# A change to a kernel

A Trainium2 kernel in Tile for eight cores. Each change is traced through the code before it is run; then its result is given, and at the end why.

## The inputs

From the reference program:

~~~python
kernel_name = 'mk_vit_tower_d1_tok_img768_r4_924ded'
~~~

The reference program's inputs, by name, type and shape, before any split over the cores:

~~~text
x: bfloat16 [8, 3, 128, 128]
L0_tok_gamma: bfloat16 [3840]
L0_tok_beta: bfloat16 [3840]
L0_tok_W: bfloat16 [3840, 192]
L0_tok_b: bfloat16 [192]
L0_attn_W_in: bfloat16 [902, 192]
L0_attn_conv_w: bfloat16 [512, 1, 4]
L0_attn_conv_b: bfloat16 [512]
L0_attn_dt_bias: bfloat16 [6]
L0_attn_A_log: bfloat16 [6]
L0_attn_D_param: bfloat16 [6]
L0_attn_norm_w: bfloat16 [384]
L0_attn_W_out: bfloat16 [192, 384]
L0_ffn_Ws: bfloat16 [192, 9]
L0_ffn_bs: bfloat16 [9]
L0_ffn_W1: bfloat16 [9, 192, 768]
L0_ffn_b1: bfloat16 [9, 768]
L0_ffn_W2: bfloat16 [9, 768, 192]
L0_ffn_b2: bfloat16 [9, 192]
~~~

## The kernel

This version passes the check below.

~~~python
from concourse import mybir, bass
import contextlib
F32 = mybir.dt.float32
BF = mybir.dt.bfloat16
U32 = mybir.dt.uint32
AF = mybir.ActivationFunctionType
OP = mybir.AluOpType
AX = mybir.AxisListType
ET = mybir.EngineType
def input_shard_spec():
    return {"x": (("core_a", "core_b", "hbm"), None, None, None)}
def bc(ap, axis, n):
    a = ap.unsqueeze(axis)
    shape = list(a.shape)
    shape[axis] = n
    return a.broadcast_to(shape)
def kernel(tc, ins, outs):
    nc = tc.nc
    ins = {k: v[tuple([slice(None)] * len(v.shape))] for k, v in ins.items()}
    x = ins["x"]
    out = outs[0][:, :, :]
    EPS = 1e-5
    es = contextlib.ExitStack()
    with es:
        cp = es.enter_context(tc.sbuf_pool(name="const", bufs=1))
        wk = es.enter_context(tc.sbuf_pool(name="work", bufs=1))
        ps = es.enter_context(tc.psum_pool(name="ps", bufs=1))
        es.enter_context(tc.manual_schedule(engines={ET.PE, ET.Activation, ET.SP, ET.DVE, ET.Pool}))
        mm, act, dve, pool, sp_q = nc.tensor.matmul, nc.scalar, nc.vector, nc.gpsimd, nc.sync
        def sb(shape, dt, name, p=wk):
            return p.tile(shape, dt, name=name)
        def zero(eng, ap2d):
            eng.memset(ap2d.bitcast(U32), 0)
        pa = ps.tile([128, 512], F32, name="pa")
        pb = ps.tile([128, 512], F32, name="pb")
        pc = ps.tile([128, 512], F32, name="pc")
        pd = ps.tile([128, 512], F32, name="pd")
        px_pool = contextlib.ExitStack()
        pxp = px_pool.enter_context(tc.psum_pool(name="pxp", bufs=1))
        pX = pxp.tile([128, 4, 2, 256], F32, name="pX")
        Xa = sb([128, 3, 3, 128], BF, "Xa")
        Xb = sb([128, 2, 3, 128], BF, "Xb")
        Wz = sb([128, 3, 192], BF, "Wz", cp)
        Wx = sb([128, 4, 192], BF, "Wx", cp)
        cwr = sb([128, 2048], BF, "cwr", cp)
        cwB = sb([128, 4, 512], BF, "cwB", cp)
        WxT0 = sb([128, 512], BF, "WxT0", cp)
        WxT1 = sb([64, 512], BF, "WxT1", cp)
        Wt = sb([128, 30, 192], BF, "Wt", cp)
        gb = sb([128, 2, 30], BF, "gb", cp)
        Wo = sb([128, 384], BF, "Wo", cp)
        Wo2 = sb([64, 384], BF, "Wo2", cp)
        w1a = sb([128, 9, 768], BF, "w1a", cp)
        w1b = sb([65, 9, 768], BF, "w1b", cp)
        w2 = sb([128, 9, 6, 192], BF, "w2", cp)
        Wdt = sb([6, 192], BF, "Wdt", cp)
        trow = sb([66, 192], BF, "trow", cp)
        WcT0 = sb([128, 4, 512], BF, "WcT0", cp)
        WcT1 = sb([65, 4, 512], BF, "WcT1", cp)
        WzT0 = sb([128, 384], BF, "WzT0", cp)
        WzT1 = sb([65, 384], BF, "WzT1", cp)
        WdtT0 = sb([128, 6], BF, "WdtT0", cp)
        WdtT1 = sb([65, 6], BF, "WdtT1", cp)
        Alog = sb([128, 6], BF, "Alog", cp)
        Dp = sb([128, 6], BF, "Dp", cp)
        nw = sb([128, 384], BF, "nw", cp)
        Ws0 = sb([128, 9], BF, "Ws0", cp)
        Ws1 = sb([65, 9], BF, "Ws1", cp)
        b2 = sb([9, 192], BF, "b2", cp)
        Win = ins["L0_attn_W_in"]
        W1, W2 = ins["L0_ffn_W1"], ins["L0_ffn_W2"]
        KC = [0, 6, 12, 18, 23, 27, 30]
        def tokrows(t, width, c0, cn):
            return bass.AP(t.tensor, t.offset + c0, [[30 * width, 8], [240 * width, 16], [1, cn]])
        xh = x[0].rearrange("c h w -> h c w")
        zz = sb([128, 512], BF, "zz", cp)
        ones = sb([128, 132], BF, "ones", cp)
        zero(dve, zz[:])
        dve.memset(ones[:], 1.0)
        dve.memset(Xa[:, 1, :, 0:1], 0.0)
        dve.memset(Xa[:, 2, :, 127:128], 0.0)
        sp_q.dma_start(out=Xa[:, 0], in_=xh)
        act.preload_act_table_set("natural_log_exp_and_others")
        act.dma_start(out=cwr[0:128:32, :], in_=ins["L0_attn_conv_w"].rearrange("c o k -> o (c k)").broadcast_to([4, 2048]))
        for i in range(6):
            if i == 0:
                sp_q.dma_start(out=Wx[:], in_=Win[384:896, :].rearrange("(p j) m -> p j m", j=4))
            sp_q.dma_start(out=Wt[:, KC[i]:KC[i + 1], :], in_=tokrows(ins["L0_tok_W"], 192, KC[i] * 192, (KC[i + 1] - KC[i]) * 192))
        sp_q.dma_start(out=Wz[:], in_=Win[0:384, :].rearrange("(p j) m -> p j m", j=3))
        sp_q.dma_start(out=Wo[:], in_=ins["L0_attn_W_out"][0:128, :])
        sp_q.dma_start(out=Wo2[:], in_=ins["L0_attn_W_out"][128:192, :])
        for e0 in range(0, 9, 3):
            sp_q.dma_start(out=w1a[:, e0:e0 + 3, :], in_=W1[e0:e0 + 3, 0:128, :].rearrange("e d f -> d e f"))
            sp_q.dma_start(out=w1b[0:64, e0:e0 + 3, :], in_=W1[e0:e0 + 3, 128:192, :].rearrange("e d f -> d e f"))
            if e0 == 0:
                sp_q.dma_start(out=Ws0[:], in_=ins["L0_ffn_Ws"][0:128, :])
                sp_q.dma_start(out=Ws1[0:64, :], in_=ins["L0_ffn_Ws"][128:192, :])
                sp_q.dma_start(out=Ws1[64:65, :], in_=ins["L0_ffn_bs"].unsqueeze(0))
                sp_q.dma_start(out=b2[:], in_=ins["L0_ffn_b2"])
                sp_q.dma_start(out=w1b[64:65, :, :], in_=ins["L0_ffn_b1"].unsqueeze(0))
        for e in range(9):
            sp_q.dma_start(out=w2[:, e].rearrange("p (a i) d -> p a (i d)", i=2), in_=W2[e].rearrange("(a p i) d -> p a (i d)", a=3, i=2))
        act.dma_start(out=gb[:, 0], in_=tokrows(ins["L0_tok_gamma"], 1, 0, 30))
        act.dma_start(out=gb[:, 1], in_=tokrows(ins["L0_tok_beta"], 1, 0, 30))
        dve.memset(trow[64:66, :], 0.0)
        Xq = sb([128, 3, 128], BF, "Xq")
        def asel(o, i, pattern, base, cm, cmp, fill=0.0):
            pool.affine_select(out=o, in_=i, pattern=pattern, base=base, channel_multiplier=cm, compare_op=cmp, fill=fill)
        def warm(n, N=512, o=None):
            for _ in range(n):
                mm((pc if o is None else o)[:, 0:N], lhsT=zz[:, 0:128], rhs=zz[:, 0:N], start=True, stop=True)
        warm(4)
        warm(1, 256)
        def taps(k, o):
            mm(o[:], lhsT=ones[32 * k:32 * k + 1, 0:128], rhs=cwr[32 * k:32 * k + 1, k:2048:4], start=True, stop=True, tile_position=(32 * k, 0))
        identP = sb([128, 132], BF, "identP", cp)
        ident = identP[:, 2:130]
        xG = sb([128, 30, 64], BF, "xG")
        onef = sb([128, 8], F32, "onef", cp)
        mk = sb([128, 2, 8], F32, "mk", cp)
        mkb = sb([128, 2, 8], BF, "mkb", cp)
        mt = sb([128, 2, 8], F32, "mt", cp)
        own = mk[:, 1]
        pool.memset(onef[:], 1.0)
        asel(identP[:], ones[:], [[-1, 132]], 2, 1, OP.is_equal)
        for d, o in enumerate([pc, pd]):
            mm(o[:, 0:384], lhsT=identP[:, 1 + 2 * d:129 + 2 * d], rhs=Xa[:, 0].rearrange("p c w -> p (c w)"), start=True, stop=True)
        act.copy(Xb[:, 0].rearrange("p c w -> p (c w)"), pc[:, 0:384])
        asel(own, onef[:], [[-16, 8]], 0, 1, OP.is_ge)
        asel(own, own, [[16, 8]], 15, -1, OP.is_ge)
        asel(mt[:, 0], onef[:], [[-16, 8]], 1, 1, OP.is_ge)
        asel(mt[:, 0], mt[:, 0], [[16, 8]], 14, -1, OP.is_ge)
        asel(mt[:, 1], onef[:], [[-16, 8]], -1, 1, OP.is_ge)
        asel(mt[:, 1], mt[:, 1], [[16, 8]], 16, -1, OP.is_ge)
        pool.memset(xG[:].bitcast(U32)[:, :, 1:32], 0)
        pool.dma_start(out=Wdt[:], in_=Win[896:902, :])
        pool.dma_start(out=trow[65:66, :], in_=ins["L0_tok_b"].unsqueeze(0))
        pool.dma_start(out=WdtT1[64:65, :], in_=ins["L0_attn_dt_bias"].unsqueeze(0))
        pool.dma_start(out=WcT1[64:65, :, :], in_=bc(ins["L0_attn_conv_b"].unsqueeze(0), 1, 4))
        pool.dma_start(out=Alog[:], in_=ins["L0_attn_A_log"].partition_broadcast(128))
        pool.dma_start(out=nw[:], in_=ins["L0_attn_norm_w"].partition_broadcast(128))
        pool.dma_start(out=Dp[:], in_=ins["L0_attn_D_param"].partition_broadcast(128))
        uT0 = sb([128, 67], BF, "uT0")
        uT1 = sb([65, 67], BF, "uT1")
        vT0 = sb([128, 64], BF, "vT0")
        vT1 = sb([65, 64], BF, "vT1")
        pool.memset(uT0[:, 0:3], 0.0)
        pool.memset(uT1[0:64, 0:3], 0.0)
        pool.memset(uT1[64:65, :], 0.25)
        zero(pool, WzT1[64:65, :])
        pool.memset(vT1[64:65, :], 1.0)
        J = sb([128, 32], BF, "J", cp)
        T = sb([128, 2, 240], BF, "T", cp)
        zero(dve, T[:].rearrange("p a m -> p (a m)"))
        onec = sb([128, 1], F32, "onec", cp)
        epst = sb([64, 1], F32, "epst", cp)
        st = sb([64, 2], BF, "st")
        xT = sb([128, 30, 64], BF, "xT")
        dve.memset(onec[:], 1.0)
        dve.memset(epst[:], EPS)
        dve.tensor_tensor(J[:], ident[:, 0:32], ident[:, 32:64], OP.add)
        dve.tensor_tensor(J[:], J[:], ident[:, 64:96], OP.add)
        dve.tensor_tensor(T[:, :, 112:128], J[:].rearrange("p (a h) -> p a h", a=2), ident[:, 96:128].rearrange("p (a h) -> p a h", a=2), OP.add)
        dve.tensor_copy(Xa[:, 1, :, 1:128], Xa[:, 0, :, 0:127])
        dve.tensor_copy(Xa[:, 2, :, 0:127], Xa[:, 0, :, 1:128])
        dve.tensor_tensor(Xq[:], Xa[:, 0], Xa[:, 0], OP.mult)
        dve.tensor_tensor(mkb[:, 1], mt[:, 0], mt[:, 1], OP.add)
        dve.tensor_copy(mkb[:, 0], own)
        dve.tensor_tensor(mk[:, 0], own, mkb[:, 1], OP.add)
        dve.tensor_copy(Xb[:, 1].rearrange("p c w -> p (c w)"), pd[:, 0:384])
        def patch(X, c0, n, a):
            ps0 = X[:].ap[0][0]
            for i in range(2):
                for c in range(4):
                    for g in range(4):
                        bb = X[32 * g:32 * g + 32, 0, 0, 0:1]
                        mov = bass.AP(bb.tensor, bb.offset + 4 * c + 2 * i, [[ps0, 32], [128, n], [1, 2], [16, 8]])
                        mm(pX[32 * c:32 * c + 32, g, a, c0 * 16:(c0 + n) * 16], lhsT=T[32 * g:32 * g + 32, a, 112 - 16 * i:144 - 16 * i], rhs=mov, start=(i == 0), stop=(i == 1), tile_position=(32 * g, 32 * c))
        pS = pX[:, 0, :, 240:256].rearrange("p d (f t) -> p d f t", f=2)
        Lk = sb([128, 2, 2, 8, 8], F32, "Lk")
        patch(Xa, 0, 9, 0)
        patch(Xa, 0, 9, 1)
        act.copy(xG[:, :, 0:2], gb[:].rearrange("p t k -> p k t"))
        pxt0 = pa[:, 0:256].bitcast(BF)
        pxt1 = pc[0:64, 0:256].bitcast(BF)
        for j in range(4):
            nc.tensor.transpose(pxt0[:, j * 128:(j + 1) * 128], Wx[:, j, 0:128], ident)
        act.copy(WxT0[:].rearrange("m (p j) -> m j p", j=4), pxt0.rearrange("m (j p) -> m j p", j=4))
        patch(Xb, 9, 6, 0)
        patch(Xb, 9, 6, 1)
        for d, src in enumerate([Xa[:, 0], Xq[:]]):
            for c in range(3):
                mm(pS[:, d].rearrange("p f t -> p (f t)"), lhsT=src[:, c, :], rhs=mkb[:].rearrange("p f t -> p (f t)"), start=(c == 0), stop=(c == 2))
        for j in range(4):
            nc.tensor.transpose(pxt1[:, j * 128:(j + 1) * 128], Wx[:, j, 128:192], ident)
        act.copy(WxT1[:].rearrange("m (p j) -> m j p", j=4), pxt1.rearrange("m (j p) -> m j p", j=4))
        taps(1, pd)
        act.copy(cwB[:, 1], pd[:])
        e2 = sb([64, 1], F32, "e2")
        nmu = sb([64, 1], F32, "nmu")
        nvar = sb([64, 1], F32, "nvar")
        lnv = sb([64, 1], F32, "lnv")
        rstd0 = sb([64, 1], F32, "rstd0")
        ev0 = sb([64, 1], F32, "ev0")
        pXv = pX[:].rearrange("p g a c -> p (g a) c")[:, :, 0:240].rearrange("p r (k b w) -> p b k r w", b=2, w=8)
        P = pa[0:64, 256:448]
        def evac(k0, k1):
            if k0 < 15 < k1:
                evac(k0, 15)
                evac(15, k1)
                return
            b = k0 // 15
            o = xT[:, k0:k1, 0:64].rearrange("p k (r w) -> p k r w", w=8)
            dve.tensor_tensor(o, pXv[:, b, k0 - b * 15:k1 - b * 15], bc(bc(gb[:, 0, k0:k1], 2, 8), 3, 8), OP.mult)
        def gm(k):
            mm(pb[64:128, 0:192], lhsT=xG[:, k, :], rhs=Wt[:, k, :], start=(k == 0), stop=(k == 29))
        def pmm(c):
            for k in range(KC[c], KC[c + 1]):
                if k + 3 < 30:
                    gm(k + 3)
                mm(P, lhsT=xT[:, k, 0:64], rhs=Wt[:, k, :], start=(k == 0), stop=False)
        pst = pd[:, 128:160].bitcast(BF)
        stT = sb([66, 64], BF, "stT")
        gbw = sb([66, 192], BF, "gbw")
        for k in range(3):
            gm(k)
        evac(0, 3)
        evac(3, KC[1])
        evac(KC[1], KC[2])
        for d in range(2):
            dve.tensor_tensor(Lk[:, d], bc(pS[:, d], 3, 8), bc(mk[:], 2, 8), OP.mult)
        evac(KC[2], KC[3])
        pool.tensor_tensor(WcT1[0:64, 1], WxT1[:], cwB[0:64, 1], OP.mult)
        pmm(0)
        pmm(1)
        for d in range(2):
            for f in range(2):
                mm(pd[0:64, d:d + 1], lhsT=Lk[:, d, f].rearrange("p a b -> p (a b)"), rhs=onec[:], start=(f == 0), stop=(f == 1))
        pmm(2)
        U = sb([128, 64], BF, "U", cp)
        Ls = sb([128, 64], BF, "Ls", cp)
        expA = sb([128, 3], F32, "expA")
        UA = sb([128, 3, 64], F32, "UA", cp)
        DI = sb([128, 3, 64], BF, "DI", cp)
        for r in range(2):
            hf = slice(r * 64, r * 64 + 64)
            asel(U[hf], ones[hf, 0:64], [[1, 64]], 0, -1, OP.is_ge)
            asel(Ls[hf], ones[hf, 0:64], [[-1, 64]], 0, 1, OP.is_gt)
        evac(KC[3], KC[4])
        evac(KC[4], KC[5])
        evac(KC[5], KC[6])
        px_pool.close()
        ps2 = es.enter_context(tc.psum_pool(name="ps2", bufs=1))
        put = ps2.tile([128, 512], F32, name="put")
        junk = ps2.tile([128, 512], F32, name="junk")
        pe_ = ps2.tile([128, 512], F32, name="pe_")
        pf_ = ps2.tile([128, 512], F32, name="pf_")
        pmm(3)
        taps(0, junk)
        taps(2, pe_)
        taps(3, pf_)
        dve.tensor_scalar(nmu[:], pd[0:64, 0:1], -1.0 / 3840, None, OP.mult)
        dve.tensor_scalar(e2[:], pd[0:64, 1:2], 1.0 / 3840, EPS, OP.mult, OP.add)
        dve.tensor_scalar(st[:, 0:1], pd[0:64, 0:1], -1.0 / 3840, None, OP.mult)
        dve.scalar_tensor_tensor(nvar[:], nmu[:], nmu[:], e2[:], OP.mult, OP.subtract)
        act.activation(lnv[:], nvar[:], AF.Ln, scale=-1.0)
        act.activation(st[:, 1:2], lnv[:], AF.Exp, scale=0.5)
        act.activation(rstd0[:], lnv[:], AF.Exp, scale=-0.5)
        dve.tensor_tensor(WcT0[:, 1], WxT0[:], cwB[:, 1], OP.mult)
        dve.tensor_copy(cwB[:, 0], junk[:])
        act.copy(cwB[:, 2], pe_[:])
        act.copy(cwB[:, 3], pf_[:])
        pool.tensor_tensor(WcT1[0:64, 0], WxT1[:], cwB[0:64, 0], OP.mult)
        pool.tensor_tensor(WcT1[0:64, 2], WxT1[:], cwB[0:64, 2], OP.mult)
        dve.tensor_scalar(ev0[:], nvar[:], -EPS, None, OP.mult)
        for r in range(2):
            hf = slice(r * 64, r * 64 + 64)
            act.activation(expA[hf], Alog[hf, r:6:2], AF.Exp)
        pool.tensor_scalar(WdtT1[64:65, :], WdtT1[64:65, :], 4.0, None, OP.mult)
        pool.tensor_scalar(expA[:], expA[:], -1.0, None, OP.mult)
        pool.tensor_tensor(UA[:], bc(expA[:], 2, 64), bc(U[:], 1, 3), OP.mult)
        pool.tensor_tensor(Wo[:], Wo[:], nw[:], OP.mult)
        pmm(4)
        nc.tensor.transpose(pst[64:66, :], st[:], ident[0:64, 0:64], tile_position=(0, 64))
        dve.tensor_copy(stT[64:66, :], pst[64:66, :])
        pmm(5)
        dve.tensor_tensor(gbw[64:66, :], pb[64:66, 0:192], trow[64:66, :], OP.add)
        dve.tensor_tensor(WcT0[:, 0], WxT0[:], cwB[:, 0], OP.mult)
        pzt0 = pd[:, 0:192].bitcast(BF)
        pzt1 = pc[0:64, 256:448].bitcast(BF)
        for j in range(3):
            nc.tensor.transpose(pzt1[:, j * 128:(j + 1) * 128], Wz[:, j, 128:192], ident[:])
        mm(P, lhsT=stT[64:66, :], rhs=gbw[64:66, :], start=False, stop=True)
        halves = [slice(0, 64), slice(64, 128)]
        bn = sb([64, 6], F32, "bn")
        mv = sb([64, 2], F32, "mv")
        l1 = sb([64, 1], F32, "l1")
        r1 = sb([64, 1], F32, "r1")
        u = sb([64, 192], BF, "u")
        dr1 = sb([64, 64], BF, "dr1")
        h0 = sb([64, 192], F32, "h0")
        dve.bn_stats(bn[:], P)
        dve.bn_aggr(mv[:], bn[:])
        for j in range(3):
            nc.tensor.transpose(pzt0[:, j * 128:(j + 1) * 128], Wz[:, j, 0:128], ident[:])
        pwd = pd[:, 256:288].bitcast(BF)
        nc.tensor.transpose(pwd[:, 0:6], Wdt[:, 0:128], ident[0:6, 0:6])
        nc.tensor.transpose(pwd[0:64, 8:14], Wdt[:, 128:192], ident[0:6, 0:6])
        warm(3, 512, pe_)
        act.copy(WzT1[0:64, :].rearrange("m (p j) -> m j p", j=3), pzt1.rearrange("m (j p) -> m j p", j=3))
        act.activation(l1[:], mv[:, 1:2], AF.Ln, bias=ev0[:])
        act.activation(r1[:], l1[:], AF.Exp, scale=-0.5)
        act.activation(h0[:], P, AF.Copy, scale=rstd0[:])
        dve.tensor_scalar(u[:], P, mv[:, 0:1], None, OP.subtract)
        dve.tensor_copy(WdtT0[:], pwd[:, 0:6])
        dve.tensor_copy(WdtT1[0:64, :], pwd[0:64, 8:14])
        dve.tensor_scalar(dr1[:], ident[0:64, 0:64], r1[:], None, OP.mult)
        mm(put[:, 0:64], lhsT=u[:, 0:128], rhs=dr1[:], start=True, stop=True)
        mm(junk[0:64, 64:128], lhsT=u[:, 128:192], rhs=dr1[:], start=True, stop=True)
        warm(1, 512, pe_)
        act.copy(uT0[:, 3:67], put[:, 0:64])
        act.copy(uT1[0:64, 3:67], junk[0:64, 64:128])
        dve.tensor_tensor(WcT0[:, 2], WxT0[:], cwB[:, 2], OP.mult)
        dve.tensor_tensor(WcT0[:, 3], WxT0[:], cwB[:, 3], OP.mult)
        dve.tensor_tensor(WcT1[0:64, 3], WxT1[:], cwB[0:64, 3], OP.mult)
        act.copy(WzT0[:].rearrange("m (p j) -> m j p", j=3), pzt0.rearrange("m (j p) -> m j p", j=3))
        U0 = uT0[:, 3:67]
        U1 = uT1[:, 3:67]
        pdt = put[:, 64:67]
        pBC = pf_[:, 0:64]
        px = pc[:, 0:192]
        pz = pb[:, 256:448]
        pseg = junk[:, 128:320]
        pG = pf_[:, 128:192]
        def pairs(o, terms, first=True, last=True):
            for i, (l, w) in enumerate(terms):
                for r in range(2):
                    mm(o[halves[r]], lhsT=l, rhs=w(r), start=(first and i == 0), stop=(last and i == len(terms) - 1))
        pairs(pdt, [(U0, lambda r: WdtT0[:, r:6:2]), (U1, lambda r: WdtT1[:, r:6:2])])
        def xw(k, wc):
            return lambda r: wc[:, k, 0:384].rearrange("p (h two c) -> p two h c", two=2, c=64)[:, r]
        for k in range(4):
            mm(pBC, lhsT=WcT0[:, k, 384:512], rhs=uT0[:, k:k + 64], start=(k == 0), stop=False)
        for k in range(4):
            mm(pBC, lhsT=WcT1[:, k, 384:512], rhs=uT1[:, k:k + 64], start=False, stop=(k == 3))
        for j in range(3):
            mm(pb[:, 256 + j * 64:320 + j * 64], lhsT=WzT0[:, j * 128:(j + 1) * 128], rhs=U0, start=True, stop=False)
            mm(pb[:, 256 + j * 64:320 + j * 64], lhsT=WzT1[:, j * 128:(j + 1) * 128], rhs=U1, start=False, stop=True)
        pairs(px, [(uT0[:, k:k + 64], xw(k, WcT0)) for k in range(4)], last=False)
        pairs(px, [(uT1[:, k:k + 64], xw(k, WcT1)) for k in range(4)], first=False)
        dta = sb([128, 3], F32, "dta")
        dte = sb([128, 3], F32, "dte")
        dtl = sb([128, 3], F32, "dtl")
        dt = sb([128, 3], F32, "dt")
        rA = sb([128, 3, 64], BF, "rA")
        Udt = sb([128, 3, 64], F32, "Udt")
        def sig(src, n, name):
            e = sb([128, n], F32, name)
            dve.tensor_scalar(e[:], src, -1.0, 60.0, OP.mult, OP.min)
            return e
        def ex(e):
            act.activation(e[:], e[:], AF.Exp)
        def ln1(e):
            act.activation(e[:], e[:], AF.Ln, bias=1.0)
        def exn(e):
            act.activation(e[:], e[:], AF.Exp, scale=-1.0)
        E = sb([128, 3, 64], BF, "E")
        WoT = sb([128, 3, 192], BF, "WoT", cp)
        BC = sb([64, 2, 64], BF, "BC")
        xs = sb([128, 3, 64], BF, "xs")
        Gu = sb([128, 3, 64], BF, "Gu")
        M = sb([128, 3, 64], BF, "M")
        sz = sb([128, 192], BF, "sz")
        act.activation(dta[:], pdt, AF.Abs)
        act.activation(dte[:], dta[:], AF.Exp, scale=-1.0)
        act.activation(dtl[:], dte[:], AF.Ln, bias=1.0)
        sBC = sig(pBC, 64, "sBC")
        szg = sig(pz, 192, "szg")
        dve.scalar_tensor_tensor(dt[:], pdt, 0.0, dtl[:], OP.max, OP.add)
        ex(sBC)
        dve.tensor_tensor(rA[:], bc(dt[:], 2, 64), UA[:], OP.mult)
        pool.tensor_tensor(Udt[:], bc(dt[:], 2, 64), bc(U[:], 1, 3), OP.mult)
        pool.tensor_tensor(Wo2[:], Wo2[:], nw[0:64, :], OP.mult)
        for r in range(2):
            hf = slice(r * 64, r * 64 + 64)
            asel(DI[hf], bc(Dp[hf, r:6:2], 2, 64), [[0, 3], [-1, 64]], 0, 1, OP.is_equal)
        m0 = sb([64, 1], F32, "m0")
        v0e = sb([64, 1], F32, "v0e")
        r0q = sb([64, 1], F32, "r0q")
        pool.tensor_tensor(m0[:], mv[:, 0:1], rstd0[:], OP.mult)
        pool.tensor_tensor(r0q[:], rstd0[:], rstd0[:], OP.mult)
        pool.tensor_tensor(v0e[:], mv[:, 1:2], r0q[:], OP.mult)
        pool.tensor_scalar(v0e[:], v0e[:], EPS, None, OP.add)
        h0c = sb([64, 192], F32, "h0c")
        pool.tensor_scalar(h0c[:], h0[:], m0[:], None, OP.subtract)
        hTs = [sb([128, 448], BF, f"hT{i}") for i in range(9)]
        for t in hTs:
            pool.memset(t[:, 384:448], 0.0)
        I2 = sb([128, 64], BF, "I2", cp)
        for r in range(2):
            pool.tensor_copy(I2[r * 64:r * 64 + 64, :], ident[r * 64:r * 64 + 64, r * 64:r * 64 + 64])
        iota9 = sb([128, 9], F32, "iota9", cp)
        pool.iota(iota9[:], [[1, 9]], base=0, channel_multiplier=0, allow_small_or_imprecise_dtypes=True)
        warm(1, 512, pe_)
        for r in range(2):
            mm(pseg[halves[r]], lhsT=Ls[halves[r]], rhs=rA[halves[r]].rearrange("p h l -> p (h l)"), start=True, stop=True)
        warm(1, 256, pe_)
        ln1(sBC)
        sx = sig(px, 192, "sx")
        ex(szg)
        exn(sBC)
        ln1(szg)
        ex(sx)
        act.activation(E[:].rearrange("p h l -> p (h l)"), pseg, AF.Exp)
        ln1(sx)
        dve.tensor_tensor(BC[:, 0], sBC[0:64, :], pBC[0:64], OP.mult)
        dve.tensor_tensor(BC[:, 1], sBC[64:128, :], pBC[64:128], OP.mult)
        for r in range(2):
            mm(pG[halves[r]], lhsT=BC[:, 0], rhs=BC[:, 1], start=True, stop=True)
        pot = pd[:].bitcast(BF)
        for j in range(3):
            nc.tensor.transpose(pot[:, j * 192:j * 192 + 128], Wo[:, j * 128:(j + 1) * 128], ident[:])
        for j in range(3):
            nc.tensor.transpose(pot[:, j * 192 + 128:j * 192 + 192], Wo2[:, j * 128:(j + 1) * 128], ident[0:64, 0:64])
        warm(2, 512, pe_)
        exn(sx)
        exn(szg)
        act.copy(WoT[:], pot[:, 0:576].rearrange("p (j d) -> p j d", j=3))
        dve.tensor_tensor(Gu[:], bc(pG, 1, 3), Udt[:], OP.mult)
        dve.tensor_tensor(M[:], E[:], Gu[:], OP.mult)
        dve.tensor_tensor(xs[:].rearrange("p h c -> p (h c)"), sx[:], px, OP.mult)
        dve.tensor_tensor(sz[:], szg[:], pz, OP.mult)
        py = pf_[:, 256:448]
        for j in range(3):
            for i, w in enumerate([DI, M]):
                for r in range(2):
                    mm(pf_[halves[r], 256 + j * 64:320 + j * 64], lhsT=xs[halves[r], j, :], rhs=w[halves[r], j, :], start=(i == 0), stop=(i == 1))
        warm(1, 512, pe_)
        gT = sb([128, 3, 64], BF, "gT")
        sq = sb([128, 3, 64], BF, "sq")
        vq = sb([64, 1], F32, "vq")
        rq = sb([64, 1], F32, "rq")
        h1 = sb([64, 192], F32, "h1")
        pO = pe_[0:64, 0:192]
        pq = pa[0:64, 0:1]
        dve.tensor_tensor(gT[:].rearrange("p j t -> p (j t)"), py, sz[:], OP.mult)
        dve.tensor_tensor(sq[:], gT[:], gT[:], OP.mult)
        for j in range(3):
            mm(pO, lhsT=gT[:, j, :], rhs=WoT[:, j, :], start=(j == 0), stop=(j == 2))
        for j in range(3):
            mm(pq, lhsT=sq[:, j, :], rhs=ones[:, 0:1], start=(j == 0), stop=(j == 2))
        bnO = sb([64, 6], F32, "bnO")
        mvO = sb([64, 2], F32, "mvO")
        hO = sb([64, 192], F32, "hO")
        cO = sb([64, 1], F32, "cO")
        c2 = sb([64, 1], F32, "c2")
        ve2 = sb([64, 1], F32, "ve2")
        r2 = sb([64, 1], F32, "r2")
        v = sb([64, 192], BF, "v")
        dr2 = sb([64, 64], BF, "dr2")
        Oc = sb([64, 192], F32, "Oc")
        act.activation(vq[:], pq, AF.Ln, scale=1.0 / 384, bias=epst[:])
        act.activation(rq[:], vq[:], AF.Exp, scale=-0.5)
        dve.bn_stats(bnO[:], pO)
        dve.scalar_tensor_tensor(hO[:], pO, 2.0 / 192, h0c[:], OP.mult, OP.mult, accum_out=cO[:])
        dve.bn_aggr(mvO[:], bnO[:])
        dve.scalar_tensor_tensor(c2[:], mvO[:, 1:2], rq[:], cO[:], OP.mult, OP.add)
        dve.tensor_scalar(Oc[:], pO, mvO[:, 0:1], None, OP.subtract)
        act.activation(ve2[:], c2[:], AF.Ln, scale=rq[:], bias=v0e[:])
        act.activation(r2[:], ve2[:], AF.Exp, scale=-0.5)
        act.preload_act_table_set("gelu_and_others")
        dve.scalar_tensor_tensor(v[:], Oc[:], rq[:], h0c[:], OP.mult, OP.add)
        dve.tensor_scalar(dr2[:], ident[0:64, 0:64], r2[:], None, OP.mult)
        warm(6, 512, pd)
        mm(put[:, 0:64], lhsT=v[:, 0:128], rhs=dr2[:], start=True, stop=True)
        mm(junk[0:64, 0:64], lhsT=v[:, 128:192], rhs=dr2[:], start=True, stop=True)
        dve.tensor_copy(vT0[:], put[:, 0:64])
        dve.tensor_copy(vT1[0:64, :], junk[0:64, 0:64])
        dve.scalar_tensor_tensor(h1[:], pO, rq[:], h0[:], OP.mult, OP.add)
        phs = [pc, pd, pe_, pf_, put, pc, pd, pe_, pf_]
        pos = [pa, pb, junk, pa, pb, pa, put, pc]
        def hid(j):
            return slice((j // 2) * 256 + j % 2, (j // 2) * 256 + 256, 2)
        def w1mm(e):
            ph = phs[e]
            for j in range(6):
                mm(ph[:, j * 64:(j + 1) * 64], lhsT=w1a[:, e, hid(j)], rhs=vT0[:], start=True, stop=False)
                mm(ph[:, j * 64:(j + 1) * 64], lhsT=w1b[:, e, hid(j)], rhs=vT1[:], start=False, stop=True)
        def gelu(e):
            act.activation(hTs[e][:, 0:384], phs[e][:, 0:384], AF.Gelu)
        lg = sb([128, 9], F32, "lg")
        m8 = sb([128, 8], F32, "m8")
        hm = sb([128, 1], F32, "hm")
        ix = sb([128, 8], U32, "ix")
        th = sb([128, 9], F32, "th")
        ixf = sb([128, 1], F32, "ixf")
        den = sb([128, 9], F32, "den")
        rden = sb([128, 9], F32, "rden")
        exs = sb([128, 9], F32, "exs")
        sm = sb([128, 1], F32, "sm")
        pe = sb([128, 1], F32, "pe")
        we = sb([128, 9], F32, "we")
        ope = sb([128, 1], F32, "ope")
        web = sb([64, 9], BF, "web")
        wT = sb([9, 64], BF, "wT")
        osb = sb([64, 192], BF, "osb")
        pl = pa[:, 0:9]
        pwT = junk[0:9, 448:480].bitcast(BF)
        pb2 = junk[0:64, 0:192]
        for r in range(2):
            mm(pl[halves[r]], lhsT=vT0[:], rhs=Ws0[:], start=True, stop=False)
            mm(pl[halves[r]], lhsT=vT1[:], rhs=Ws1[:], start=False, stop=True)
        w1mm(0)
        w1mm(1)
        dve.tensor_copy(lg[:], pl)
        dve.max(m8[:], lg[:])
        dve.tensor_scalar(hm[:], m8[:, 0:1], -0.5, None, OP.mult)
        dve.max_index(ix[:], m8[:], lg[:])
        gelu(0)
        act.activation(th[:], lg[:], AF.Tanh, scale=0.5, bias=hm[:])
        gelu(1)
        for e in range(2, 5):
            w1mm(e)
            gelu(e)
        oh = sb([128, 9], F32, "oh")
        dve.tensor_copy(ixf[:], ix[:, 0:1])
        dve.tensor_scalar(oh[:], iota9[:], ixf[:], None, OP.is_equal)
        dve.tensor_scalar(oh[:, 0:1], oh[:, 0:1], -1.0, None, OP.add)
        dve.tensor_scalar(den[:], th[:], -1.0, 1.0, OP.mult, OP.add)
        dve.reciprocal(rden[:], den[:])
        dve.scalar_tensor_tensor(exs[:], th[:], 1.0, rden[:], OP.add, OP.mult, accum_out=sm[:])
        dve.reciprocal(pe[:], sm[:])
        dve.tensor_scalar(we[:, 0:1], oh[:, 0:1], pe[:], 1.0, OP.mult, OP.add)
        dve.tensor_scalar(we[:, 1:9], oh[:, 1:9], pe[:], None, OP.mult)
        acc2 = [sb([128, 192], F32, f"acc{i}") for i in range(2)]
        accb = [sb([128, 192], BF, f"accb{i}") for i in range(2)]
        tb = [sb([128, 192], BF, f"tb{i}") for i in range(2)]
        th8 = [sb([128, 96], BF, f"th8{i}") for i in range(2)]
        def w2mm(e):
            po = None if e == 8 else pos[e][:, 256:448]
            if e == 8:
                for i in range(2):
                    ph = [pd, pe_][i][:, 256:352]
                    for jj in range(3):
                        for r in range(2):
                            j = 2 * jj + r
                            mm(ph[halves[r]], lhsT=hTs[8][:, j * 64:j * 64 + 64], rhs=w2[:, 8, j, i * 96:i * 96 + 96], start=(jj == 0), stop=(jj == 2))
                    if i == 0:
                        act.activation(th8[0][:], ph, AF.Copy, scale=we[:, 8:9])
                    else:
                        dve.tensor_scalar(th8[1][:], ph, we[:, 8:9], None, OP.mult)
                return
            for jj in range(3):
                for r in range(2):
                    j = 2 * jj + r
                    mm(po[halves[r]], lhsT=hTs[e][:, j * 64:j * 64 + 64], rhs=w2[:, e, j, :], start=(jj == 0), stop=(jj == 2))
            i = e % 2
            if e == 6:
                act.activation(tb[0][:], po, AF.Copy, scale=we[:, e:e + 1])
            elif e == 7:
                dve.tensor_scalar(tb[1][:], po, we[:, e:e + 1], None, OP.mult)
            elif e < 2:
                dve.tensor_scalar(acc2[i][:], po, we[:, e:e + 1], None, OP.mult)
            else:
                dve.scalar_tensor_tensor((accb if e >= 4 else acc2)[i][:], po, we[:, e:e + 1], acc2[i][:], OP.mult, OP.add)
        dve.tensor_copy(web[:], we[0:64, :])
        for w2s, w1s in [((0, 1, 2, 3), (5, 6, 7, 8)), ((4, 5, 6, 7, 8), ())]:
            for f in w2s:
                w2mm(f)
            if w2s[0] == 0:
                nc.tensor.transpose(pwT, web[:], ident[0:64, 0:64])
                dve.tensor_copy(wT[:], pwT)
            for f in w1s:
                w1mm(f)
                gelu(f)
            if w2s[0] == 0:
                mm(pb2, lhsT=wT[:], rhs=b2[:], start=True, stop=False)
        for t in [accb[0], accb[1], tb[0], tb[1]]:
            mm(pb2, lhsT=I2[:], rhs=t[:], start=False, stop=False)
        for i in range(2):
            mm(pb2[:, i * 96:i * 96 + 96], lhsT=I2[:], rhs=th8[i][:], start=False, stop=(i == 1))
        dve.tensor_tensor(osb[:], pb2, h1[:], OP.add)
        every = sb([32, 8, 384], BF, "every")
        with tc.collective(replica_groups=[list(range(8))], shared_outs=[every[:]], sems=1) as cc:
            (recv,) = cc.sems
            inc = cc.remote_dma_broadcast_einops(every[:], osb[:], remote_sem=recv, repeat="R (p i) f -> S p R (i f)", sizes={"i": 2})
            cc.wait_inc(recv, inc, acquire=[every[:]])
        sp_q.dma_start(out=out.rearrange("b (p i) d -> p b (i d)", i=2), in_=every[:])
~~~

## The check

Each version is built for the chip and then run in the instruction-level simulator with its race detector on. The run must end, and the outputs must be finite and agree with the reference within bounds. A version can fail by a data race, a semaphore race, a deadlock, NaN or inf, wrong values, a read of memory that it has not written, or a refusal by the build. The simulator fills memory that was never written with NaN and refuses most reads of bytes that still belong to an earlier tile. Tile gives a tile its slot at its first write; tiles of one tag take their slots in the order in which the code first writes them, while other ready work may be reordered; a deadlock over slots is found when the kernel is built. The race detector takes semaphore waits and drains, with what follows from them, as order. Queue order serves between TensorE's matmuls and transposes, except in the row-tile case below; on another engine it does not order a compute instruction's write after an earlier compute instruction's read, whatever the distance. It also counts as data races, when nothing orders them, two engines on one PSUM bank and 32-partition quadrant, reads included; two matmuls from different row tiles of one tiling mode into one bank and quadrant; and two Pool instructions in which different Q7 cores both read or both write the same 16 partitions, the cores being counted from each operand's start partition. A wait on an engine's compute instruction covers its earlier compute instructions. Most reads of SBUF or PSUM bytes last written under another tensor's name are refused, padding included.

## Change 1, to the kernel above

~~~diff
--- before.py
+++ after.py
@@ -50,8 +50,8 @@
         gb = sb([128, 2, 30], BF, "gb", cp)
         Wo = sb([128, 384], BF, "Wo", cp)
         Wo2 = sb([64, 384], BF, "Wo2", cp)
-        w1a = sb([128, 9, 768], BF, "w1a", cp)
-        w1b = sb([65, 9, 768], BF, "w1b", cp)
+        w1 = sb([128, 5, 3, 768], BF, "w1", cp)
+        B1 = sb([128, 400], BF, "B1", cp)
         w2 = sb([128, 9, 6, 192], BF, "w2", cp)
         Wdt = sb([6, 192], BF, "Wdt", cp)
         trow = sb([66, 192], BF, "trow", cp)
@@ -64,8 +64,7 @@
         Alog = sb([128, 6], BF, "Alog", cp)
         Dp = sb([128, 6], BF, "Dp", cp)
         nw = sb([128, 384], BF, "nw", cp)
-        Ws0 = sb([128, 9], BF, "Ws0", cp)
-        Ws1 = sb([65, 9], BF, "Ws1", cp)
+        Ws = sb([64, 3, 9], BF, "Ws", cp)
         b2 = sb([9, 192], BF, "b2", cp)
         Win = ins["L0_attn_W_in"]
         W1, W2 = ins["L0_ffn_W1"], ins["L0_ffn_W2"]
@@ -76,6 +75,7 @@
         zz = sb([128, 512], BF, "zz", cp)
         ones = sb([128, 132], BF, "ones", cp)
         zero(dve, zz[:])
+        zero(dve, B1[:])
         dve.memset(ones[:], 1.0)
         dve.memset(Xa[:, 1, :, 0:1], 0.0)
         dve.memset(Xa[:, 2, :, 127:128], 0.0)
@@ -89,17 +89,20 @@
         sp_q.dma_start(out=Wz[:], in_=Win[0:384, :].rearrange("(p j) m -> p j m", j=3))
         sp_q.dma_start(out=Wo[:], in_=ins["L0_attn_W_out"][0:128, :])
         sp_q.dma_start(out=Wo2[:], in_=ins["L0_attn_W_out"][128:192, :])
-        for e0 in range(0, 9, 3):
-            sp_q.dma_start(out=w1a[:, e0:e0 + 3, :], in_=W1[e0:e0 + 3, 0:128, :].rearrange("e d f -> d e f"))
-            sp_q.dma_start(out=w1b[0:64, e0:e0 + 3, :], in_=W1[e0:e0 + 3, 128:192, :].rearrange("e d f -> d e f"))
+        for sl, e0 in enumerate([0, 2, 4, 5, 7]):
+            if e0 == 4:
+                for h in range(2):
+                    sp_q.dma_start(out=w1[64 * h:64 * h + 64, sl, :, 384 * h:384 * h + 384], in_=W1[4, :, 384 * h:384 * h + 384].rearrange("(p c) f -> p c f", c=3))
+            else:
+                sp_q.dma_start(out=w1[:, sl].rearrange("p c f -> p (c f)"), in_=W1[e0:e0 + 2].rearrange("e (p c) f -> (e p) (c f)", c=3))
             if e0 == 0:
-                sp_q.dma_start(out=Ws0[:], in_=ins["L0_ffn_Ws"][0:128, :])
-                sp_q.dma_start(out=Ws1[0:64, :], in_=ins["L0_ffn_Ws"][128:192, :])
-                sp_q.dma_start(out=Ws1[64:65, :], in_=ins["L0_ffn_bs"].unsqueeze(0))
+                sp_q.dma_start(out=Ws[:], in_=ins["L0_ffn_Ws"].rearrange("(p c) e -> p c e", c=3))
+                for h in range(2):
+                    sp_q.dma_start(out=B1[64 * h:64 * h + 18, 0:384], in_=ins["L0_ffn_b1"].rearrange("e (h f) -> (e h) f", h=2))
+                sp_q.dma_start(out=B1[0:1, 384:393], in_=ins["L0_ffn_bs"].unsqueeze(0))
                 sp_q.dma_start(out=b2[:], in_=ins["L0_ffn_b2"])
-                sp_q.dma_start(out=w1b[64:65, :, :], in_=ins["L0_ffn_b1"].unsqueeze(0))
         for e in range(9):
-            sp_q.dma_start(out=w2[:, e].rearrange("p (a i) d -> p a (i d)", i=2), in_=W2[e].rearrange("(a p i) d -> p a (i d)", a=3, i=2))
+            sp_q.dma_start(out=w2[:, e].rearrange("p (a i) d -> p a (i d)", i=3), in_=W2[e].rearrange("(a p i) d -> p a (i d)", a=2, i=3))
         act.dma_start(out=gb[:, 0], in_=tokrows(ins["L0_tok_gamma"], 1, 0, 30))
         act.dma_start(out=gb[:, 1], in_=tokrows(ins["L0_tok_beta"], 1, 0, 30))
         dve.memset(trow[64:66, :], 0.0)
@@ -142,13 +145,7 @@
         pool.dma_start(out=Dp[:], in_=ins["L0_attn_D_param"].partition_broadcast(128))
         uT0 = sb([128, 67], BF, "uT0")
         uT1 = sb([65, 67], BF, "uT1")
-        vT0 = sb([128, 64], BF, "vT0")
-        vT1 = sb([65, 64], BF, "vT1")
-        pool.memset(uT0[:, 0:3], 0.0)
-        pool.memset(uT1[0:64, 0:3], 0.0)
-        pool.memset(uT1[64:65, :], 0.25)
-        zero(pool, WzT1[64:65, :])
-        pool.memset(vT1[64:65, :], 1.0)
+        vT = sb([128, 3, 64], BF, "vT")
         J = sb([128, 32], BF, "J", cp)
         T = sb([128, 2, 240], BF, "T", cp)
         zero(dve, T[:].rearrange("p a m -> p (a m)"))
@@ -310,8 +307,8 @@
         act.copy(WzT1[0:64, :].rearrange("m (p j) -> m j p", j=3), pzt1.rearrange("m (j p) -> m j p", j=3))
         act.activation(l1[:], mv[:, 1:2], AF.Ln, bias=ev0[:])
         act.activation(r1[:], l1[:], AF.Exp, scale=-0.5)
+        dve.tensor_scalar(u[:], P, mv[:, 0:1], None, OP.subtract)
         act.activation(h0[:], P, AF.Copy, scale=rstd0[:])
-        dve.tensor_scalar(u[:], P, mv[:, 0:1], None, OP.subtract)
         dve.tensor_copy(WdtT0[:], pwd[:, 0:6])
         dve.tensor_copy(WdtT1[0:64, :], pwd[0:64, 8:14])
         dve.tensor_scalar(dr1[:], ident[0:64, 0:64], r1[:], None, OP.mult)
@@ -442,13 +439,27 @@
         rq = sb([64, 1], F32, "rq")
         h1 = sb([64, 192], F32, "h1")
         pO = pe_[0:64, 0:192]
-        pq = pa[0:64, 0:1]
+        pq = pb[0:64, 0:1]
         dve.tensor_tensor(gT[:].rearrange("p j t -> p (j t)"), py, sz[:], OP.mult)
         dve.tensor_tensor(sq[:], gT[:], gT[:], OP.mult)
         for j in range(3):
             mm(pO, lhsT=gT[:, j, :], rhs=WoT[:, j, :], start=(j == 0), stop=(j == 2))
         for j in range(3):
             mm(pq, lhsT=sq[:, j, :], rhs=ones[:, 0:1], start=(j == 0), stop=(j == 2))
+        phs = [pc, pd, pf_, pb, (put, junk), pc, pd, pf_, pb]
+        pl = pa[:, 0:9]
+        def b1mm(e, g):
+            hg = halves[g]
+            for i in range(3):
+                o = phs[e][:, 0:384].rearrange("p (h i t) -> p i h t", h=2, i=3)[:, i]
+                mm(o, lhsT=B1[hg, i:384:3], rhs=bc(ident[hg, 64 * g + 2 * e:64 * g + 2 * e + 2], 2, 64), start=(i == 0), stop=False)
+        for e in [0, 1, 2]:
+            b1mm(e, e % 2)
+        for i in range(3):
+            for h in range(2):
+                mm(phs[4][h][:, h * 192 + i * 64:h * 192 + i * 64 + 64], lhsT=B1[halves[h], i:384:3], rhs=bc(ident[halves[h], 64 * h + 8 + h], 1, 64), start=(i == 0), stop=False)
+        warm(5, 512, pa)
+        mm(pl, lhsT=ones[0:64, 0:128], rhs=B1[0:64, 384:393], start=True, stop=False)
         bnO = sb([64, 6], F32, "bnO")
         mvO = sb([64, 2], F32, "mvO")
         hO = sb([64, 192], F32, "hO")
@@ -460,6 +471,7 @@
         dr2 = sb([64, 64], BF, "dr2")
         Oc = sb([64, 192], F32, "Oc")
         act.activation(vq[:], pq, AF.Ln, scale=1.0 / 384, bias=epst[:])
+        b1mm(3, 1)
         act.activation(rq[:], vq[:], AF.Exp, scale=-0.5)
         dve.bn_stats(bnO[:], pO)
         dve.scalar_tensor_tensor(hO[:], pO, 2.0 / 192, h0c[:], OP.mult, OP.mult, accum_out=cO[:])
@@ -471,22 +483,27 @@
         act.preload_act_table_set("gelu_and_others")
         dve.scalar_tensor_tensor(v[:], Oc[:], rq[:], h0c[:], OP.mult, OP.add)
         dve.tensor_scalar(dr2[:], ident[0:64, 0:64], r2[:], None, OP.mult)
-        warm(6, 512, pd)
-        mm(put[:, 0:64], lhsT=v[:, 0:128], rhs=dr2[:], start=True, stop=True)
-        mm(junk[0:64, 0:64], lhsT=v[:, 128:192], rhs=dr2[:], start=True, stop=True)
-        dve.tensor_copy(vT0[:], put[:, 0:64])
-        dve.tensor_copy(vT1[0:64, :], junk[0:64, 0:64])
-        dve.scalar_tensor_tensor(h1[:], pO, rq[:], h0[:], OP.mult, OP.add)
-        phs = [pc, pd, pe_, pf_, put, pc, pd, pe_, pf_]
-        pos = [pa, pb, junk, pa, pb, pa, put, pc]
+        pvT = pe_[:, 256:448].rearrange("p (c t) -> p c t", c=3)
+        for c in range(3):
+            for r in range(2):
+                mm(pvT[halves[r], c], lhsT=v[:, c:192:3], rhs=dr2[:], start=True, stop=True)
+        dve.tensor_copy(vT[:, 0], pvT[:, 0])
+        dve.tensor_copy(vT[:, 1:3], pvT[:, 1:3])
+        pos = [pa, pe_, put, junk, pa, pe_, pc, pd]
         def hid(j):
-            return slice((j // 2) * 256 + j % 2, (j // 2) * 256 + 256, 2)
-        def w1mm(e):
-            ph = phs[e]
-            for j in range(6):
-                mm(ph[:, j * 64:(j + 1) * 64], lhsT=w1a[:, e, hid(j)], rhs=vT0[:], start=True, stop=False)
-                mm(ph[:, j * 64:(j + 1) * 64], lhsT=w1b[:, e, hid(j)], rhs=vT1[:], start=False, stop=True)
+            return slice((j // 3) * 384 + j % 3, (j // 3) * 384 + 384, 3)
+        def w1mm(slot, below, above):
+            for c in range(3):
+                for (l, r) in zip(below, above):
+                    for (e, j, o), h in [(l, halves[0]), (r, halves[1])]:
+                        mm(o[:, j * 64:(j + 1) * 64], lhsT=w1[h, slot, c, hid(j)], rhs=vT[h, c], start=False, stop=(c == 2 and (l, r) == (below[-1], above[-1])))
+        def w1pair(slot, e):
+            w1mm(slot, [(e, j, phs[e]) for j in range(6)], [(e + 1, j, phs[e + 1]) for j in range(6)])
         def gelu(e):
+            if e == 4:
+                for h in range(2):
+                    act.activation(hTs[e][:, h * 192:h * 192 + 192], phs[e][h][:, h * 192:h * 192 + 192], AF.Gelu)
+                return
             act.activation(hTs[e][:, 0:384], phs[e][:, 0:384], AF.Gelu)
         lg = sb([128, 9], F32, "lg")
         m8 = sb([128, 8], F32, "m8")
@@ -504,34 +521,35 @@
         web = sb([64, 9], BF, "web")
         wT = sb([9, 64], BF, "wT")
         osb = sb([64, 192], BF, "osb")
-        pl = pa[:, 0:9]
-        pwT = junk[0:9, 448:480].bitcast(BF)
-        pb2 = junk[0:64, 0:192]
-        for r in range(2):
-            mm(pl[halves[r]], lhsT=vT0[:], rhs=Ws0[:], start=True, stop=False)
-            mm(pl[halves[r]], lhsT=vT1[:], rhs=Ws1[:], start=False, stop=True)
-        w1mm(0)
-        w1mm(1)
+        pwT = pa[0:9, 0:32].bitcast(BF)
+        pb2 = pf_[0:64, 0:192]
+        for c in range(3):
+            for r in range(2):
+                mm(pl[halves[r]], lhsT=vT[0:64, c], rhs=Ws[:, c], start=False, stop=(c == 2))
+        w1pair(0, 0)
         dve.tensor_copy(lg[:], pl)
         dve.max(m8[:], lg[:])
         dve.tensor_scalar(hm[:], m8[:, 0:1], -0.5, None, OP.mult)
         dve.max_index(ix[:], m8[:], lg[:])
+        dve.scalar_tensor_tensor(h1[:], pO, rq[:], h0[:], OP.mult, OP.add)
+        act.activation(th[:], lg[:], AF.Tanh, scale=0.5, bias=hm[:])
         gelu(0)
-        act.activation(th[:], lg[:], AF.Tanh, scale=0.5, bias=hm[:])
         gelu(1)
-        for e in range(2, 5):
-            w1mm(e)
-            gelu(e)
+        w1pair(1, 2)
+        gelu(2)
+        gelu(3)
         oh = sb([128, 9], F32, "oh")
+        dve.tensor_scalar(den[:], th[:], -1.0, 1.0, OP.mult, OP.add)
         dve.tensor_copy(ixf[:], ix[:, 0:1])
         dve.tensor_scalar(oh[:], iota9[:], ixf[:], None, OP.is_equal)
+        dve.reciprocal(rden[:], den[:])
         dve.tensor_scalar(oh[:, 0:1], oh[:, 0:1], -1.0, None, OP.add)
-        dve.tensor_scalar(den[:], th[:], -1.0, 1.0, OP.mult, OP.add)
-        dve.reciprocal(rden[:], den[:])
         dve.scalar_tensor_tensor(exs[:], th[:], 1.0, rden[:], OP.add, OP.mult, accum_out=sm[:])
         dve.reciprocal(pe[:], sm[:])
         dve.tensor_scalar(we[:, 0:1], oh[:, 0:1], pe[:], 1.0, OP.mult, OP.add)
         dve.tensor_scalar(we[:, 1:9], oh[:, 1:9], pe[:], None, OP.mult)
+        w1mm(2, [(4, j, put) for j in range(3)], [(4, j, junk) for j in range(3, 6)])
+        gelu(4)
         acc2 = [sb([128, 192], F32, f"acc{i}") for i in range(2)]
         accb = [sb([128, 192], BF, f"accb{i}") for i in range(2)]
         tb = [sb([128, 192], BF, f"tb{i}") for i in range(2)]
@@ -540,7 +558,7 @@
             po = None if e == 8 else pos[e][:, 256:448]
             if e == 8:
                 for i in range(2):
-                    ph = [pd, pe_][i][:, 256:352]
+                    ph = [put, junk][i][:, 256:352]
                     for jj in range(3):
                         for r in range(2):
                             j = 2 * jj + r
@@ -564,17 +582,23 @@
             else:
                 dve.scalar_tensor_tensor((accb if e >= 4 else acc2)[i][:], po, we[:, e:e + 1], acc2[i][:], OP.mult, OP.add)
         dve.tensor_copy(web[:], we[0:64, :])
-        for w2s, w1s in [((0, 1, 2, 3), (5, 6, 7, 8)), ((4, 5, 6, 7, 8), ())]:
-            for f in w2s:
-                w2mm(f)
-            if w2s[0] == 0:
-                nc.tensor.transpose(pwT, web[:], ident[0:64, 0:64])
-                dve.tensor_copy(wT[:], pwT)
-            for f in w1s:
-                w1mm(f)
-                gelu(f)
-            if w2s[0] == 0:
-                mm(pb2, lhsT=wT[:], rhs=b2[:], start=True, stop=False)
+        w2mm(0)
+        w2mm(1)
+        for slot, e in [(3, 5), (4, 7)]:
+            b1mm(e, 0)
+            b1mm(e + 1, 1)
+            w1pair(slot, e)
+            gelu(e)
+            gelu(e + 1)
+        w2mm(2)
+        w2mm(3)
+        nc.tensor.transpose(pwT, web[:], ident[0:64, 0:64])
+        dve.tensor_copy(wT[:], pwT)
+        w2mm(4)
+        w2mm(5)
+        mm(pb2, lhsT=wT[:], rhs=b2[:], start=True, stop=False)
+        for f in range(6, 9):
+            w2mm(f)
         for t in [accb[0], accb[1], tb[0], tb[1]]:
             mm(pb2, lhsT=I2[:], rhs=t[:], start=False, stop=False)
         for i in range(2):
~~~

### Trace

1. The hunks in order.
 - Tiles: `w1a`/`w1b` become `w1` [128,5,3,768] and `B1` [128,400]; `Ws0`/`Ws1` become `Ws` [64,3,9].
 - `zero(dve, B1[:])` is added.
 - The DMAs for W1, Ws, b1, bs and W2 get new layouts, with `(p c)` for rows and i=3 for w2.
 - `vT0`/`vT1` give way to `vT`, and the five `pool.memset`/`zero` lines after them are removed: `uT0[:, 0:3]`, `uT1[0:64, 0:3]`, `uT1[64:65, :]`, `WzT1[64:65, :]`, `vT1[64:65, :]`.
 - `u` and `h0` swap order.
 - `pq` moves from `pa` to `pb`; `phs` moves up and changes; `b1mm` seeds biases in pc, pd, pf_ and pb, and a separate loop seeds them in put and junk; `pl` gets a bias matmul.
 - `pvT` sits in pe_ columns 256:448; `pos`, `hid`, `w1mm` and `gelu` are rewritten, and `w1pair` is new.
 - `pwT` moves to pa, `pb2` to pf_; the vector lines of the router are reordered; the e==8 output moves to put/junk; the tail loop is unrolled.

2. W1 layout. Slot 0 takes `W1[0:2]` as `(e p) (c f)`: expert 0 on partitions 0-63, expert 1 on 64-127, row d=3p+c. `vT[h, c]` must hold v[:, 3p+c] on both halves. `pvT[halves[r], c]` comes from `v[:, c:192:3]`, 64 columns, for r=0,1, and the two copies into vT cover c=0 and c=1..2. The rows match. Slot 2 (expert 4) loads columns 0:384 on the lower half and 384:768 on the upper; `hid(j)` for j=0..2 stays below 384 and for j=3..5 in 384..767. Each half holds all 192 rows, so every read byte is written.

3. W2 layout. `hid(j)` gives column 384*(j//3)+j%3+3p. `W2[e]` as `(a p i)` with a=2, i=3 puts row 384a+3p+i at slot 3a+i. For j=4 both give 384+1+3p. This agrees.

4. Bias. `B1` rows 64h+0..17 hold b1 as (e h). `b1mm(e, g)` selects rows 2e and 2e+1 with two ident columns, each broadcast over 64 tokens, so output index h is 0 or 1. The output view [128,2,64] at i addresses columns h*192+i*64, which is j=3h+i. Rows 18..63 are zero from `zero(dve, B1[:])`, 400 bf16 being 200 words. For pl, row 0 of columns 384:393 holds bs, and the ones column sum over 64 rows returns bs on every output partition. Correct.

5. Do two row tiles write one bank? Expert 0 gets `b1mm(0, 0)` and the lower half in pc; expert 1 gets g=1 and the upper half in pd; 2 lower in pf_; 3 upper in pb; 4 uses put lower, junk upper; 5 lower pc, 6 upper pd, 7 lower pf_, 8 upper pb. Each bank keeps one row tile per accumulation. The seed at i=0 starts; the Trainium skill's PSUM page says that clears the bits over the bank, not the data, so i=1,2 overwrite their own columns and w1mm then adds. pvT's starts in pe_ leave pO's data alone, and pO takes no more matmuls. Closed.

6. Removed block, item by item. `vT1[64:65, :]` goes with its tile; no reader is left. `uT0` is still read: `mm(pBC, lhsT=WcT0[:, k, 384:512], rhs=uT0[:, k:k + 64], ...)` at k=0 reads columns 0..63, at k=1 columns 1..64, at k=3 columns 3..66. Who writes columns 0..2? The only other writer is `act.copy(uT0[:, 3:67], put[:, 0:64])`. No hunk adds another.

7. The same for `uT1`. Its writer is `act.copy(uT1[0:64, 3:67], junk[0:64, 64:128])`, partitions 0..63. `U1 = uT1[:, 3:67]` spans 65 partitions, so partition 64 is read. The removed `pool.memset(uT1[64:65, :], 0.25)` was its sole writer. The dt-bias row of WdtT1 (scaled by 4.0) and the conv-bias row of WcT1 (four taps) still expect that 0.25.

8. Order of first reads. `pairs(pdt, [(U0, ...), (U1, ...)])` comes first: U0 columns 3..66 are written, then U1 with partition 64 unwritten feeds put[:, 64:67]. Next pBC at k=0 reads uT0 columns 0..2, and then pz reads `WzT1[:, j*128:(j+1)*128]` on 65 partitions, where row 64 also lost its writer: the remaining `act.copy(WzT1[0:64, :]...)` stops at 63.

9. Could another tile have filled these bytes? uT0 and uT1 are distinct names in a bufs=1 pool, and WzT1 is in the const pool; no SBUF pool closes in between. A write under another name would also not count. The bytes are never written before the read, on every schedule.

10. Remaining places. `u` before `h0` puts the DVE read of pa ahead of the ACT read; the data needed (P, mv, rstd0) is unchanged. `phs[4][h]` in put/junk is seeded after uT0/uT1 and pseg have been consumed through gT. `pb2` in pf_ starts after gelu(7) is issued, and `pwT` in pa follows the acc2 read of expert 0; both are tracked tile dependencies. The SBUF total falls: w1 takes 23040 bytes against 27648 for w1a and w1b.

11. Weighing. The new MLP layout holds up at the places traced. The deleted memsets for uT0, uT1 and WzT1 leave live readers without a writer, certain on any schedule. First met is the pdt matmul reading uT1 partition 64. The forecast is a read of never-written memory; its NaN reaching dt and the outputs would be the consequence rather than the first cause.

Verdict before the run: it reads memory that it has not written, or goes out of bounds (chance of passing: 3 in 100).

### Result

The version read memory that it had not written, or went out of bounds.

~~~text
concourse.bass_interp.WorkerFailure: Worker process crashed during simulation: 1 (exit code 1), 2 (exit code 1), 3 (exit code 1), 4 (exit code 1), 5 (exit code 1), 6 (exit code 1), 7 (exit code 1), 8 (exit code 1)
Worker 1 raised RuntimeError: Attempt to read data for sbuf tensor uT1_216 (id: 44) accessed memory that's partially uninitialized
(The other workers' errors are in this exception's `raised`, and on stderr.)
~~~

## Trying a fix

Steps 7 and 8 found it: the message's `uT1_216` is `uT1`, whose partition 64 lost its only writer. Steps 6 and 8 name the same slip in `uT0[:, 0:3]` and `WzT1[64:65, :]`. The pad columns `uT1[0:64, 0:3]` also need their zeros back.

~~~diff
--- before.py
+++ after.py
@@ -147,4 +147,8 @@
         uT1 = sb([65, 67], BF, "uT1")
         vT = sb([128, 3, 64], BF, "vT")
+        pool.memset(uT0[:, 0:3], 0.0)
+        pool.memset(uT1[0:64, 0:3], 0.0)
+        pool.memset(uT1[64:65, :], 0.25)
+        zero(pool, WzT1[64:65, :])
         J = sb([128, 32], BF, "J", cp)
         T = sb([128, 2, 240], BF, "T", cp)
~~~

Every byte of `uT0`, `uT1` and `WzT1` that the matmuls read has a writer again, with the values that the bias rows expect, on the engine and at the place of the passing kernel. No space is added. The remaining risk is a fault in the new MLP that the crash hid, in its row tiles, bank reuse or seeded sums; the layouts and bank handovers traced agree, so a pass is expected. Chance of passing: 86 in 100.

The patched version passed the check.

The run passed: with the four writers back, the new MLP layout ends the check clean; the patched version was not run on a chip. The patch cures the fault and keeps the change's new layouts, giving up only the removal of those four lines; no other place needs mending. They went in together, so the need for the `uT0[:, 0:3]`, `uT1[0:64, 0:3]` and `WzT1` lines rests on the code, not on a run of each alone.

## Why change 1 failed

The rule is from the check: a matmul's read of memory that was never written is refused. In the first passing kernel the four deleted memset and zero lines met it for the three surviving tiles, and only the `vT1` line belonged to a retired one.

A chip would be harmed, by the code's arithmetic: leftover bytes would replace the bias factor, padding and zero row in live matmuls (not run).

The trace in hindsight. The forecast was right. Step 7 decided it, with step 8 placing the first such read at `pdt`; the message names the tensor, not the instruction, so that placing rests on the code. Recounted: 23040 against 27648 bytes for the W1 tiles, 200 words for `B1`, columns 3 to 66 for the fourth tap. The further faults named, `uT0` columns 0 to 2 and `WzT1` row 64, are absent from the patched version, which restores their writers. The new MLP layout, checked in steps 2 to 5 and 10 and found sound there, passes the simulator in that version.

To carry over. When a change deletes a block of memsets because one tile is retired, list each deleted line's target separately. For every surviving tile, compare the written partitions and columns with those that any instruction reads, including bias rows and padding columns.
